# A change to a kernel

A Trainium2 kernel in raw Bass. Each change is traced through the code before it is run; then its result is given, and at the end why.

## The inputs

The reference program's inputs, by name, type and shape:

~~~text
L0_attn_x: float32 [4, 512, 256]
L0_attn_Wqk: float32 [256, 256]
L0_attn_bqk: float32 [256]
L0_attn_Wv: float32 [256, 256]
L0_attn_bv: float32 [256]
L0_attn_Wu: float32 [256, 256]
L0_attn_bu: float32 [256]
L0_attn_Wo: float32 [256, 256]
L0_attn_bo: float32 [256]
L0_attn_ln_g: float32 [256]
L0_attn_ln_b: float32 [256]
L0_ffn_gate_kernel: float32 [256, 8]
L0_ffn_w0_kernel: float32 [8, 256, 512]
L0_ffn_w1_kernel: float32 [8, 256, 512]
L0_ffn_wo_kernel: float32 [8, 512, 256]
~~~

## The kernel

This version passes the check below. Parts that the changes do not touch are left out, as marked.

~~~python
import concourse.bass as bass
from concourse import mybir
from contextlib import ExitStack
def linear_attention_then_top2_moe(nc, x, Wqk, bqk, Wv, bv, Wu, bu, Wo, bo, ln_g, ln_b, gate, w0, w1, wo, out):
    f32, f16, bf16, i32 = mybir.dt.float32, mybir.dt.float16, mybir.dt.bfloat16, mybir.dt.int32
    ALU, ACT, AX = mybir.AluOpType, mybir.ActivationFunctionType, mybir.AxisListType
    P = 128
    T, E = x.shape
    EXPERTS, _, MLP = w0.shape
    TILES = T // P
    PER = 4
    GROUPS = TILES // PER
    DH = 16
    KT = E // P
    MT = MLP // P
    EPS = 1e-5
    TOP = 2
    REGION = T + P
    SPARE = EXPERTS * REGION
    BLOCKS = (TOP * T + EXPERTS * (P - 1)) // P
    XW, WW, IW = 256.0, 256.0, 64.0
    HI, LO, COMB, TOK, ROW = 0, E // 2, E, E + EXPERTS, E + 16
    CH = 1024
    NCH = 3
    EW = NCH * CH
    sent = nc.dram_tensor("sent", (SPARE + P, ROW), f32).ap()
    ctx = ExitStack()
    with ctx:
        def sb(name, shape, dt):
            return ctx.enter_context(nc.sbuf_tensor(name, shape, dt))
        def pb(name, shape, dt):
            return ctx.enter_context(nc.psum_tensor(name, shape, dt))
        def sem(name):
            return ctx.enter_context(nc.semaphore(name))
        ident = sb("ident", [P, P], f32)
        ident16 = sb("ident16", [P, P], f16)
        before = sb("before", [P, P], bf16)
# ... lines 38 to 45 left out
        oneE = sb("oneE", [P, EXPERTS], f32)
        tokno = sb("tokno", [P, TILES], i32)
        padrows = sb("padrows", [P, ROW], f32)
        gamma = sb("gamma", [P, KT], f32)
        beta = sb("beta", [P, KT], f32)
        warm = sb("warm", [P, 1], f32)
        wcat = sb("wcat", [P, KT, 3 * E], f32)
        wout = sb("wout", [P, KT, E], f32)
        gatew = sb("gatew", [P, KT, EXPERTS], f32)
        bias3 = sb("bias3", [3, 4 * E], bf16)
        BC = 4 * E // P
        bcol = sb("bcol", [P, BC], f32)
        brest = sb("brest", [P, BC], f32)
        bparts = sb("bparts", [P, 3, BC], bf16)
        stage = sb("stage", [P, NCH, CH], f32)
        w_hi = sb("w_hi", [P, EXPERTS, EW], f16)
        w_lo = sb("w_lo", [P, EXPERTS, EW], f16)
        room = sb("room", [P, 2 * TILES * E], f32)
        xall = room[:, 0:TILES * E].rearrange("p (t e) -> p t e", e=E)
        uring = room[:, TILES * E:TILES * E + 8 * E].rearrange("p (t e) -> p t e", e=E)
        st1 = sb("st1", [P, TILES, 6], f32)
        mv1 = sb("mv1", [P, TILES, 2], f32)
        ve1 = sb("ve1", [P, TILES], f32)
        rs1 = sb("rs1", [P, TILES], f32)
        nm1 = sb("nm1", [P, TILES], f32)
        xn = sb("xn", [P, 2, E], f32)
        xT = sb("xT", [P, 2, KT, P], f32)
        eq = sb("eq", [P, 2, E], f32)
        th = sb("th", [P, 2, 2 * E], f32)
        q = sb("q", [P, 2, E], f32)
        vv = sb("vv", [P, 2, E], f32)
        QR = 8
        qT = sb("qT", [P, QR, KT * P], f32)
        kv = sb("kv", [P, 2, KT * P], f32)
        st2 = sb("st2", [P, QR, 6], f32)
        mv2 = sb("mv2", [P, QR, 2], f32)
        ve2 = sb("ve2", [P, QR], f32)
        rs2 = sb("rs2", [P, QR], f32)
        nm2 = sb("nm2", [P, QR], f32)
        on = sb("on", [P, 2, E], f32)
        onT = sb("onT", [P, KT * P], f32)
        yT = sb("yT", [P, 2, KT * P], f32)
        x2 = sb("x2", [P, PER, E], f32)
        st3 = sb("st3", [P, 2, 6], f32)
        mv3 = sb("mv3", [P, 2, 2], f32)
        ve3 = sb("ve3", [P, 2], f32)
        rs3 = sb("rs3", [P, 2], f32)
        z = sb("z", [P, 2, E], f32)
        zT = sb("zT", [P, KT * P], f32)
        rows = sb("rows", [P, QR, ROW], f32)
        lg = sb("lg", [P, PER, EXPERTS], f32)
        lg2 = sb("lg2", [P, PER, EXPERTS], f32)
        same = sb("same", [P, PER, EXPERTS], f32)
        first = sb("first", [P, PER, EXPERTS], f32)
        oh0 = sb("oh0", [P, PER, EXPERTS], f32)
        oh1 = sb("oh1", [P, PER, EXPERTS], f32)
        c0 = sb("c0", [P, PER, EXPERTS], f32)
        c1 = sb("c1", [P, PER, EXPERTS], f32)
        chosen = sb("chosen", [P, 2, PER, EXPERTS], bf16)
        sofar = sb("sofar", [P, 2, EXPERTS], bf16)
        inside = sb("inside", [P, EXPERTS], bf16)
        m0 = sb("m0", [P, PER], f32)
        m1 = sb("m1", [P, PER], f32)
        k0 = sb("k0", [P, PER], f32)
        dm = sb("dm", [P, PER], f32)
        ex = sb("ex", [P, PER], f32)
        p0 = sb("p0", [P, PER], f32)
        p1 = sb("p1", [P, PER], f32)
        place = sb("place", [P, PER, EXPERTS], f32)
        slots = sb("slots", [P, TOP, PER], f32)
        slots_i = sb("slots_i", [P, 3, TOP, PER], i32)
        count = sb("count", [P, EXPERTS], f32)
        nblk = sb("nblk", [P, EXPERTS], f32)
        ends = sb("ends", [P, EXPERTS], f32)
        padoff = sb("padoff", [P, EXPERTS], f32)
        bexp_i = sb("bexp_i", [P, BLOCKS], i32)
        boff_i = sb("boff_i", [P, BLOCKS], i32)
        padoff_i = sb("padoff_i", [P, EXPERTS], i32)
        at = [0]
        def cut(words):
            at[0] += words
            return room[:, at[0] - words:at[0]]
        SL = 4
        blk = [cut(ROW) for _ in range(SL)]
        sil = [cut(MLP) for _ in range(2)]
        inter = [cut(MLP) for _ in range(2)]
        xb = [cut(2 * KT * P // 2).bitcast(f16).rearrange("p (k t) -> p k t", t=P) for _ in range(2)]
        ih = [cut(MLP // 2).bitcast(f16).rearrange("p (k t) -> p k t", t=P) for _ in range(2)]
        il = [cut(MLP // 2).bitcast(f16).rearrange("p (k t) -> p k t", t=P) for _ in range(2)]
        ys = [cut(E) for _ in range(SL)]
        over = cut(EXPERTS * TILES).rearrange("p (e t) -> p e t", t=TILES)
        past = cut(BLOCKS * EXPERTS).rearrange("p (j e) -> p j e", e=EXPERTS)
        past2 = cut(BLOCKS * EXPERTS).rearrange("p (j e) -> p j e", e=EXPERTS)
        bexp = cut(BLOCKS)
        bstart = cut(BLOCKS)
        boff = cut(BLOCKS)
        assert at[0] <= 2 * TILES * E
        bank = [pb(f"bank{n}", [P, 512], f32) for n in range(8)]
        pVU = [bank[0][:, :], bank[1][:, :]]
        pQ = [bank[2][:, 0:E], bank[3][:, 0:E]]
        pXT = [bank[2][:, E:2 * E], bank[3][:, E:2 * E]]
        pKV = bank[4][:, 0:KT * P]
        pQT = pXT
        pO = [bank[5][:, 0:E]] * (TILES - PER) + [bank[n][:, 0:E] for n in range(PER)]
        pYT = bank[5][:, E:2 * E]
        pW = bank[6][:, 0:E]
        pZT = bank[7][:, 0:E]
        pG = bank[7][:, E:E + EXPERTS]
        pR = [bank[6][:, E:E + PER * EXPERTS]] + [bank[4][:, E:E + PER * EXPERTS]] * 4
        pC = bank[4][:, 400:400 + EXPERTS]
        pH0 = [bank[0][:, :], bank[2][:, :]]
        pH1 = [bank[1][:, :], bank[3][:, :]]
        pXB = bank[4][:, 0:KT * P].bitcast(f16).rearrange("p (k t) -> p k t", t=P)
        pIT = bank[5][:, :]
        pY = [bank[6][:, 0:E], bank[7][:, 0:E]]
        s_const = sem("s_const")
        s_xin = [sem(f"s_xin{g}") for g in range(GROUPS)]
        s_wA = sem("s_wA")
        s_wB = sem("s_wB")
        s_brow = sem("s_brow")
        s_warm = sem("s_warm")
        s_fill = sem("s_fill")
        s_bsplit = sem("s_bsplit")
        s_bias3 = sem("s_bias3")
        s_gb = sem("s_gb")
        s_gbh = sem("s_gbh")
        s_stage = [sem(f"s_stage{n}") for n in range(NCH)]
        s_whi = sem("s_whi")
        s_wlo = sem("s_wlo")
        s_st1 = sem("s_st1")
        s_mv1 = sem("s_mv1")
        s_ve1 = sem("s_ve1")
        s_rs1 = sem("s_rs1")
        s_xn = sem("s_xn")
        s_XT = sem("s_XT")
        s_xT = sem("s_xT")
        s_Q = sem("s_Q")
        s_V = sem("s_V")
        s_VU = sem("s_VU")
        s_exp = sem("s_exp")
        s_tanh = sem("s_tanh")
        s_em1 = sem("s_em1")
        s_q = sem("s_q")
        s_v = sem("s_v")
        s_u = sem("s_u")
        s_KV = sem("s_KV")
        s_QT = sem("s_QT")
        s_qT = sem("s_qT")
        s_kv = sem("s_kv")
        s_O = sem("s_O")
        s_st2 = sem("s_st2")
        s_mv2 = sem("s_mv2")
        s_ve2 = sem("s_ve2")
        s_rs2 = sem("s_rs2")
        s_nm2 = sem("s_nm2")
        s_on = sem("s_on")
        s_onT = sem("s_onT")
        s_y = sem("s_y")
        s_YT = sem("s_YT")
        s_W = sem("s_W")
        s_x2 = sem("s_x2")
        s_st3 = sem("s_st3")
        s_mv3 = sem("s_mv3")
        s_ve3 = sem("s_ve3")
        s_rs3 = sem("s_rs3")
        s_z = sem("s_z")
        s_hi = sem("s_hi")
        s_lo = sem("s_lo")
        s_ZT = sem("s_ZT")
        s_zT = sem("s_zT")
        s_G = sem("s_G")
        s_lg = sem("s_lg")
        s_route = sem("s_route")
        s_oh = sem("s_oh")
        s_meta = sem("s_meta")
        s_dm = sem("s_dm")
        s_ex = sem("s_ex")
        s_chosen = sem("s_chosen")
        s_sofar = sem("s_sofar")
        s_place = sem("s_place")
        s_R = sem("s_R")
        s_slots = sem("s_slots")
        s_sent = [sem(f"s_sent{n}") for n in range(QR)]
        s_store = [sem(f"s_store{n}") for n in range(PER)]
        s_spare = sem("s_spare")
        s_C = sem("s_C")
        s_padoff = sem("s_padoff")
        s_table = sem("s_table")
        s_padA = sem("s_padA")
        s_padS = sem("s_padS")
        s_blk = [sem(f"s_blk{n}") for n in range(SL)]
        s_XB = sem("s_XB")
        s_xb = sem("s_xb")
        s_H0 = sem("s_H0")
        s_H1 = sem("s_H1")
        s_sil = sem("s_sil")
        s_inter = sem("s_inter")
        s_IT = sem("s_IT")
        s_ih = sem("s_ih")
        s_il = sem("s_il")
        s_Y = sem("s_Y")
        s_ys = sem("s_ys")
        s_added = sem("s_added")
        block = ctx.enter_context(nc.Block())
        CONST_STEPS = 19
        def weights_of(part, e, c0_, n):
            return part[:, bass.ds(e, 1), c0_:c0_ + n].rearrange("p a n -> p (a n)")
        def chunk_source(e, c):
            return (w0, w1, wo)[c][e, :, :].rearrange("(k p) n -> p k n", p=P)
        def chunk_view(c):
            w = MLP if c < 2 else E
            return stage[:, c, :].rearrange("p (k n) -> p k n", n=w)
        GROUP = [(0, 4), (4, 4), (8, 4), (12, 4)]
        FIRST_STEP, STEPS = -1, TILES + 13
        NCHUNK = NCH * EXPERTS
        def live(i):
            return 0 <= i < TILES
        def chunks_of(i):
            each = [2] + [1] * 2 + [2, 1] * 3 + [1] * 4 + [0] * 2 + [1] * 7
            assert sum(each) == NCHUNK
            return range(sum(each[:i + 1]), sum(each[:i + 2]))
        def stats_of(i):
            j = i - 5
            return [j] if 0 <= j < TILES - PER else list(range(j, TILES)) if j == TILES - PER else []
        def routed(i, lag):
            for n, (t0, nt) in enumerate(GROUP):
                if t0 + nt - 1 == i - lag:
                    return n
            return None
        def group_of(tile):
            return max(n for n, (t0, _) in enumerate(GROUP) if t0 <= tile)
        @block.sync
        def _(sp):
            def load_x(g):
                sp.dma_start(xall[:, PER * g:PER * g + PER, :],
                             x[P * PER * g:P * PER * (g + 1), :].rearrange("(t p) e -> p t e", p=P)).then_inc(s_xin[g], 16)
            def load_stage(n):
                sp.dma_start(chunk_view(n), chunk_source(0, n)).then_inc(s_stage[n], 16)
            load_x(0)
            for n, src in enumerate((bqk, bv, bu, bo)):
                sp.dma_start(bcol[n * E // BC:(n + 1) * E // BC, :], src.rearrange("(p c) -> p c", c=BC)).then_inc(s_brow, 16)
# ... lines 287 to 315 left out
            sp.wait_ge(s_spare, 32)
            for n in range(QR):
                sp.wait_ge(s_sent[n], 16 * TOP * TILES // QR)
            def load(j, slot):
                off = sp.value_load(boff_i[0:1, bass.ds(j, 1)], min_val=0, max_val=SPARE)
                sp.dma_start(blk[slot], sent[bass.ds(off, P), :]).then_inc(s_blk[slot], 16)
# ... lines 322 to 332 left out
        def _(pool):
# ... lines 334 to 349 left out
            def ln1_scale(n):
                at_ = slice(PER * n, PER * n + PER)
                pool.wait_ge(s_ve1, n + 1)
                g.tensor_tensor(rs1[:, at_], ve1[:, at_], neghalf[:, 0:PER], ALU.pow).then_inc(s_rs1, 1)
                pool.wait_ge(s_rs1, 3 * n + 1)
                g.tensor_tensor(nm1[:, at_], mv1[:, at_, 0], rs1[:, at_], ALU.mult).then_inc(s_rs1, 1)
                pool.wait_ge(s_rs1, 3 * n + 2)
                g.tensor_scalar(nm1[:, at_], nm1[:, at_], -1.0, 1.0, ALU.mult, ALU.mult).then_inc(s_rs1, 1)
            ln1_scale(0)
            pool.wait_ge(s_const, 9)
# ... lines 360 to 369 left out
            g.iota(block128[:], [[P, BLOCKS]], base=0, channel_multiplier=0,
                   allow_small_or_imprecise_dtypes=True).then_inc(s_const, 1)
            g.iota(tokno[:], [[P, TILES]], base=0, channel_multiplier=1).then_inc(s_const, 1)
            g.memset(padrows[:], 0.0).then_inc(s_const, 1)
            pool.wait_ge(s_const, 17)
            g.iota(padrows[:, TOK:TOK + 1].bitcast(i32), [[0, 1]], base=T, channel_multiplier=1).then_inc(s_const, 1)
            g.memset(rows[:, :, TOK + 1:ROW], 0.0).then_inc(s_const, 1)
            g.dma_start(wout[:], Wo.rearrange("(k p) n -> p k n", p=P)).then_inc(s_wB, 16)
            g.dma_start(gatew[:], gate.rearrange("(k p) n -> p k n", p=P)).then_inc(s_wB, 16)
# ... lines 379 to 382 left out
            def send(i, c):
                for n, (t0, nt) in enumerate(GROUP):
                    per = 1 if t0 < 2 * PER else 2
                    first = per * (i - (t0 + nt + 11))
                    if 0 <= first < nt:
                        pool.wait_ge(s_slots, n + 1)
                        for k in range(first, first + per):
                            g.indirect_dma_start(sent, bass.IndirectOffsetOnAxis(slots_i[:, n % 3, c, k:k + 1], 0),
                                                 rows[:, (t0 + k) % QR, :], None).then_inc(s_sent[(t0 + k) % QR], 16)
            def scale(js):
                w, n = slice(js[0] % QR, js[0] % QR + len(js)), len(js)
                pool.wait_ge(s_mv2, js[-1] + 1)
                g.tensor_scalar(ve2[:, w], mv2[:, w, 1], 1.0, EPS, ALU.mult, ALU.add).then_inc(s_ve2, n)
                pool.wait_ge(s_ve2, js[-1] + 1)
                g.tensor_tensor(rs2[:, w], ve2[:, w], neghalf[:, 0:n], ALU.pow).then_inc(s_rs2, n)
                pool.wait_ge(s_rs2, js[-1] + 1)
                if n == 1:
                    g.tensor_scalar(nm2[:, w], mv2[:, w, 0], rs2[:, w], -1.0, ALU.mult, ALU.mult).then_inc(s_nm2, 1)
                else:
                    g.tensor_tensor(ve2[:, w], mv2[:, w, 0], rs2[:, w], ALU.mult).then_inc(s_ve2, n)
                    pool.wait_ge(s_ve2, js[-1] + 1 + n)
                    g.tensor_scalar(nm2[:, w], ve2[:, w], -1.0, 1.0, ALU.mult, ALU.mult).then_inc(s_nm2, n)
            for i in range(0, STEPS):
                if i in (1, 3):
                    ln1_scale((i + 3) // 2)
                if stats_of(i - 1) and i - 1 <= TILES:
                    scale(stats_of(i - 1))
                if live(i - 8):
                    n = (i - 8) % 2
                    pool.wait_ge(s_mv3, i - 7)
                    g.tensor_scalar(ve3[:, n:n + 1], mv3[:, n, 1:2], 1.0, EPS, ALU.mult, ALU.add).then_inc(s_ve3, 1)
                    pool.wait_ge(s_ve3, i - 7)
                    g.tensor_tensor(rs3[:, n:n + 1], ve3[:, n:n + 1], neghalf[:, 0:1], ALU.pow).then_inc(s_rs3, 1)
# ... lines 416 to 422 left out
            def add_block(j, slot, head):
                pool.wait_ge(s_ys, j + 1)
                if not head:
                    pool.wait_ge(s_added, 16 * j)
                pool.nop(nofuse=True)
                g.indirect_dma_start(out, bass.IndirectOffsetOnAxis(blk[slot][:, TOK:TOK + 1].bitcast(i32), 0),
                                     ys[slot], None, compute_op=ALU.add).then_inc(s_added, 16)
            add_block(0, 0, True)
            with pool.Fori(0, (BLOCKS - 3) // SL) as k:
# ... lines 432 to 436 left out
        def _(act):
# ... lines 438 to 442 left out
            def chunk_high(n):
                act.wait_ge(s_stage[n % NCH], 16 * (n // NCH + 1))
                a.activation(w_hi[:, n // NCH, n % NCH * CH:n % NCH * CH + CH], stage[:, n % NCH, :], ACT.Copy,
                             scale=WW).then_inc(s_whi, 1)
            def normalise(i):
                if live(i - 6):
                    j = i - 6
                    act.wait_ge(s_nm2, j + 1)
                    a.activation(on[:, i % 2, :], pO[j], ACT.Identity, scale=rs2[:, j % QR:j % QR + 1],
                                 bias=nm2[:, j % QR:j % QR + 1]).then_inc(s_on, 1)
            def widen(i):
                if live(i - 6):
                    if i == 6:
                        act.wait_ge(s_gbh, 2)
                    else:
                        act.wait_ge(s_y, i - 6)
                    act.wait_ge(s_YT, i - 5)
                    for k in range(KT):
                        a.activation(onT[:, k * P:(k + 1) * P], pYT[:, k * P:(k + 1) * P], ACT.Identity,
                                     scale=gamma[:, k:k + 1], bias=beta[:, k:k + 1]).then_inc(s_onT, 1)
            def evacuate_z(i):
                if live(i - 9):
                    act.wait_ge(s_ZT, i - 8)
                    a.activation(zT[:], pZT, ACT.Copy).then_inc(s_zT, 1)
                n = routed(i, 11)
                if n is not None:
                    act.wait_ge(s_dm, n + 1)
                    a.activation(ex[:, 0:GROUP[n][1]], dm[:, 0:GROUP[n][1]], ACT.Exp).then_inc(s_ex, 1)
            for i in range(FIRST_STEP, STEPS):
                if i > TILES + 1:
                    normalise(i)
                if live(i - 9):
                    if i - 9 >= QR:
                        act.wait_ge(s_sent[(i - 9) % QR], 16 * TOP)
                    act.wait_ge(s_z, i - 8)
                    a.activation(rows[:, (i - 9) % QR, HI:HI + E // 2].bitcast(f16), z[:, (i - 9) % 2, :], ACT.Copy,
                                 scale=XW).then_inc(s_hi, 1)
                if live(i):
                    act.wait_ge(s_Q, i + 1)
                    a.activation(eq[:, i % 2, :], pQ[i % 2], ACT.Exp).then_inc(s_exp, 1)
                if live(i - 1):
                    act.wait_ge(s_QT, i)
                    a.activation(qT[:, (i - 1) % QR, :], pQT[(i - 1) % 2], ACT.Copy).then_inc(s_qT, 1)
                if live(i + 1):
                    act.wait_ge(s_rs1, 3 * ((i + 1) // PER + 1))
# ... lines 488 to 511 left out
            def step(j, par):
                act.wait_ge(s_H0, j + 1)
                a.activation(sil[par], pH0[par], ACT.Silu, scale=1.0 / (XW * WW)).then_inc(s_sil, 1)
                act.wait_ge(s_IT, j + 1)
                a.activation(ih[par].rearrange("p k t -> p (k t)"), pIT, ACT.Copy).then_inc(s_ih, 1)
# ... lines 517 to 523 left out
        def _(dve):
            v = nc.vector
            def ln1_stats(grp):
                dve.wait_ge(s_xin[grp], 16)
                for i in range(PER * grp, PER * grp + PER):
                    v.bn_stats(st1[:, i, :], xall[:, i, :]).then_inc(s_st1, 1)
                for i in range(PER * grp, PER * grp + PER):
                    dve.wait_ge(s_st1, i + 1)
                    v.bn_aggr(mv1[:, i, :], st1[:, i, :]).then_inc(s_mv1, 1)
                dve.wait_ge(s_mv1, PER * grp + PER)
                v.tensor_scalar(ve1[:, PER * grp:PER * grp + PER], mv1[:, PER * grp:PER * grp + PER, 1], EPS, None,
                                ALU.add).then_inc(s_ve1, 1)
            ln1_stats(0)
            dve.wait_ge(s_brow, 64)
            v.tensor_copy(bparts[:, 0, :], bcol[:]).then_inc(s_bsplit, 1)
            dve.wait_ge(s_bsplit, 1)
            v.tensor_tensor(brest[:], bcol[:], bparts[:, 0, :], ALU.subtract).then_inc(s_bsplit, 1)
            dve.wait_ge(s_bsplit, 2)
            v.tensor_copy(bparts[:, 1, :], brest[:]).then_inc(s_bsplit, 1)
            dve.wait_ge(s_bsplit, 3)
            v.tensor_tensor(bcol[:], brest[:], bparts[:, 1, :], ALU.subtract).then_inc(s_bsplit, 1)
            dve.wait_ge(s_bsplit, 4)
            v.tensor_copy(bparts[:, 2, :], bcol[:]).then_inc(s_bsplit, 1)
            v.memset(ones16[:], 1.0).then_inc(s_fill, 1)
            v.memset(sofar[:], 0.0).then_inc(s_fill, 1)
            v.memset(oneE[:], 1.0).then_inc(s_fill, 1)
            dve.wait_ge(s_fill, 3)
            def chunk_low(n):
                dve.wait_ge(s_whi, n + 1)
                at_ = slice(n % NCH * CH, n % NCH * CH + CH)
                v.scalar_tensor_tensor(w_lo[:, n // NCH, at_], stage[:, n % NCH, :], WW, w_hi[:, n // NCH, at_],
                                       ALU.mult, ALU.subtract).then_inc(s_wlo, 1)
            chain = [0]
            def link(ins):
                chain[0] += 1
                ins.then_inc(s_route, 1)
                dve.wait_ge(s_route, chain[0])
            def wide(small, nt):
                return small.unsqueeze(2).to_broadcast([P, nt, EXPERTS])
            def route_best(n):
                nt = GROUP[n][1]
                w = slice(0, nt)
                link(v.tensor_reduce(m0[:, w], lg[:, w], AX.X, ALU.max))
                link(v.tensor_tensor(same[:, w], lg[:, w], wide(m0[:, w], nt), ALU.is_equal))
                link(v.tensor_tensor(first[:, w], same[:, w], desc[:, w], ALU.mult))
                link(v.tensor_reduce(k0[:, w], first[:, w], AX.X, ALU.max))
                v.tensor_tensor(oh0[:, w], first[:, w], wide(k0[:, w], nt), ALU.is_equal).then_inc(s_oh, 1)
            def route_second(n):
                nt = GROUP[n][1]
                w = slice(0, nt)
                dve.wait_ge(s_oh, 2 * n + 1)
                link(v.scalar_tensor_tensor(lg2[:, w], oh0[:, w], -3.0e38, lg[:, w], ALU.mult, ALU.add))
                link(v.tensor_reduce(m1[:, w], lg2[:, w], AX.X, ALU.max))
                v.tensor_tensor(dm[:, w], m1[:, w], m0[:, w], ALU.subtract).then_inc(s_dm, 1)
                link(v.tensor_tensor(same[:, w], lg2[:, w], wide(m1[:, w], nt), ALU.is_equal))
                link(v.tensor_tensor(first[:, w], same[:, w], desc[:, w], ALU.mult))
                link(v.tensor_reduce(k0[:, w], first[:, w], AX.X, ALU.max))
                v.tensor_tensor(oh1[:, w], first[:, w], wide(k0[:, w], nt), ALU.is_equal).then_inc(s_oh, 1)
            def route_count(n):
                nt = GROUP[n][1]
                dve.wait_ge(s_oh, 2 * n + 2)
                v.tensor_tensor(chosen[:, n % 2, 0:nt], oh0[:, 0:nt], oh1[:, 0:nt], ALU.add).then_inc(s_chosen, 1)
                dve.wait_ge(s_chosen, n + 1)
                with nc.allow_low_precision("counts up to 16 are exact in bf16"):
                    link(v.tensor_reduce(inside[:], chosen[:, n % 2, 0:nt].rearrange("p t e -> p e t"), AX.X, ALU.add))
                v.tensor_tensor(sofar[:, 1 - n % 2], sofar[:, n % 2], inside[:], ALU.add).then_inc(s_sofar, 1)
            def route_weights(n):
                t0, nt = GROUP[n]
                w = slice(0, nt)
                r = slice(t0 % QR, t0 % QR + nt)
                dve.wait_ge(s_ex, n + 1)
                link(v.tensor_scalar(dm[:, w], ex[:, w], 1.0, None, ALU.add))
                link(v.reciprocal(p0[:, w], dm[:, w]))
                v.tensor_tensor(c0[:, w], oh0[:, w], wide(p0[:, w], nt), ALU.mult)
                link(v.tensor_tensor(p1[:, w], ex[:, w], p0[:, w], ALU.mult))
                link(v.tensor_tensor(c1[:, w], oh1[:, w], wide(p1[:, w], nt), ALU.mult))
                v.tensor_tensor(rows[:, r, COMB:COMB + EXPERTS], c0[:, w], c1[:, w], ALU.add)
                v.tensor_copy(rows[:, r, TOK].bitcast(i32), tokno[:, t0:t0 + nt]).then_inc(s_meta, 1)
            def route_places(n):
                nt = GROUP[n][1]
                w = slice(0, nt)
                if n >= 3:
                    for t in range(GROUP[n - 3][0], sum(GROUP[n - 3])):
                        dve.wait_ge(s_sent[t % QR], 16 * TOP * (t // QR + 1))
                dve.wait_ge(s_meta, n + 1)
                dve.wait_ge(s_R, n + 1)
                v.tensor_tensor(place[:, w], pR[n][:, 0:nt * EXPERTS].rearrange("p (t e) -> p t e", e=EXPERTS),
                                region0[:, w], ALU.add).then_inc(s_place, 1)
                dve.wait_ge(s_place, n + 1)
                v.tensor_tensor(c0[:, w], place[:, w], oh0[:, w], ALU.mult)
                link(v.tensor_tensor(c1[:, w], place[:, w], oh1[:, w], ALU.mult))
                v.tensor_reduce(slots[:, 0, w], c0[:, w], AX.X, ALU.add)
                link(v.tensor_reduce(slots[:, 1, w], c1[:, w], AX.X, ALU.add))
                v.tensor_copy(slots_i[:, n % 3, :, w], slots[:, :, w]).then_inc(s_slots, 1)
            ln1_stats(1)
            for n in chunks_of(FIRST_STEP):
                chunk_low(n)
            def take_stats(i):
                for j in stats_of(i):
                    dve.wait_ge(s_O, j + 1)
                    v.bn_stats(st2[:, j % QR, :], pO[j]).then_inc(s_st2, 1)
                for j in stats_of(i):
                    dve.wait_ge(s_st2, j + 1)
                    v.bn_aggr(mv2[:, j % QR, :], st2[:, j % QR, :]).then_inc(s_mv2, 1)
            def times_u(i):
                if live(i - 6):
                    dve.wait_ge(s_onT, KT * (i - 5))
                    v.tensor_tensor(yT[:, i % 2, :], onT[:], uring[:, (i - 6) % 8, :], ALU.mult).then_inc(s_y, 1)
            def cut_kv(i):
                if i % PER == 0 and 0 < i <= TILES:
                    dve.wait_ge(s_KV, i)
                    v.tensor_tensor(kv[:, (i // PER - 1) % 2, :], pKV, headmask[:], ALU.mult).then_inc(s_kv, 1)
            for i in range(0, STEPS):
                best = routed(i, 10)
                places = routed(i, 11)
                if i == 1:
                    dve.wait_ge(s_const, CONST_STEPS)
                    dve.wait_ge(s_gb, 16 * 2 * KT)
                    v.tensor_scalar(gamma[:], gamma[:], 0.5, None, ALU.mult).then_inc(s_gbh, 1)
                    v.tensor_scalar(beta[:], beta[:], 0.5, None, ALU.mult).then_inc(s_gbh, 1)
                if live(i - 10):
                    dve.wait_ge(s_G, i - 9)
                    t0 = GROUP[group_of(i - 10)][0]
                    v.tensor_copy(lg[:, i - 10 - t0, :], pG).then_inc(s_lg, 1)
                if live(i - 8):
                    if i - 8 >= PER:
                        dve.wait_ge(s_store[(i - 8) % PER], 16 * ((i - 8) // PER))
                    dve.wait_ge(s_W, i - 7)
                    if routed(i - 1, 11) == 0:
                        dve.wait_ge(s_R, 1)
                    v.tensor_tensor(x2[:, (i - 8) % PER, :], pW, xall[:, i - 8, :], ALU.add).then_inc(s_x2, 1)
                if i - 1 <= TILES:
                    take_stats(i - 1)
                if live(i - 8):
                    dve.wait_ge(s_x2, i - 7)
                    v.bn_stats(st3[:, i % 2, :], x2[:, (i - 8) % PER, :]).then_inc(s_st3, 1)
                if live(i - 9):
                    dve.wait_ge(s_hi, i - 8)
                    r = (i - 9) % QR
                    v.scalar_tensor_tensor(rows[:, r, LO:LO + E // 2].bitcast(f16), z[:, (i - 9) % 2, :], XW,
                                           rows[:, r, HI:HI + E // 2].bitcast(f16), ALU.mult, ALU.subtract).then_inc(s_lo, 1)
                if live(i - 8):
                    dve.wait_ge(s_st3, i - 7)
                    v.bn_aggr(mv3[:, i % 2, :], st3[:, i % 2, :]).then_inc(s_mv3, 1)
                if live(i):
                    dve.wait_ge(s_exp, i + 1)
                    v.tensor_scalar(eq[:, i % 2, :], eq[:, i % 2, :], 1.0, -1.0, ALU.min, ALU.add).then_inc(s_em1, 1)
                if live(i):
                    dve.wait_ge(s_em1, i + 1)
                    v.scalar_tensor_tensor(q[:, i % 2, :], pQ[i % 2], 0.0, eq[:, i % 2, :], ALU.max, ALU.add).then_inc(s_q, 1)
                if i > TILES:
                    times_u(i)
                if i == TILES:
                    cut_kv(i)
                if live(i - 8):
                    dve.wait_ge(s_rs3, i - 7)
                    v.tensor_scalar(z[:, i % 2, :], x2[:, (i - 8) % PER, :], mv3[:, i % 2, 0:1], rs3[:, i % 2:i % 2 + 1],
                                    ALU.subtract, ALU.mult).then_inc(s_z, 1)
                if i == TILES + 1:
                    take_stats(i)
                if best is not None:
                    dve.wait_ge(s_lg, i - 9)
                    route_best(best)
                if best is not None:
                    route_second(best)
                if best is not None:
                    route_count(best)
                if places is not None:
                    route_weights(places)
                for n in chunks_of(i - 1) if i > 0 else []:
                    chunk_low(n)
                if places == len(GROUP) - 1:
                    dve.wait_ge(s_C, 1)
                    link(v.tensor_copy(count[:], pC))
                    v.tensor_tensor(padoff_i[:], count[:], region0[:, 0, :], ALU.add).then_inc(s_padoff, 1)
                if places is not None and places > 0:
                    route_places(places)
                if i in (1, 3):
                    ln1_stats((i + 3) // 2)
                if live(i):
                    dve.wait_ge(s_tanh, i + 1)
                    v.scalar_tensor_tensor(vv[:, i % 2, :], th[:, i % 2, 0:E], 1.0, pVU[i % 2][:, 0:E], ALU.add, ALU.mult)\
                     .then_inc(s_v, 1)
                    v.scalar_tensor_tensor(uring[:, i % 8, :], th[:, i % 2, E:2 * E], 1.0, pVU[i % 2][:, E:2 * E], ALU.add,
                                           ALU.mult).then_inc(s_u, 1)
                if i <= TILES:
                    times_u(i)
                if places == 0:
                    route_places(places)
                if i < TILES:
                    cut_kv(i)
            BE = [P, BLOCKS, EXPERTS]
            link(v.tensor_tensor(over, count[:].unsqueeze(2).to_broadcast([P, EXPERTS, TILES]), thresholds[:], ALU.is_gt))
            link(v.tensor_reduce(nblk[:], over, AX.X, ALU.add))
            link(v.tensor_tensor_scan(ends[:], oneE[:], nblk[:], 0.0, ALU.mult, ALU.add))
            link(v.tensor_tensor(past, ends[:].unsqueeze(1).to_broadcast(BE), blockno[:], ALU.is_le))
            link(v.tensor_reduce(bexp, past, AX.X, ALU.add))
            link(v.tensor_tensor(past2, past, nblk[:].unsqueeze(1).to_broadcast(BE), ALU.mult))
            link(v.tensor_reduce(bstart, past2, AX.X, ALU.add))
            link(v.scalar_tensor_tensor(boff, bstart, -float(P), block128[:], ALU.mult, ALU.add))
            link(v.scalar_tensor_tensor(boff, bexp, float(REGION), boff, ALU.mult, ALU.add))
            link(v.tensor_scalar(boff_i[:], boff, float(SPARE), None, ALU.min))
            link(v.tensor_scalar(bexp_i[:], bexp, float(EXPERTS - 1), None, ALU.min))
            dve.sem_inc(s_table, 1)
            def rows_turned(j, par):
                dve.wait_ge(s_XB, j + 1)
                v.tensor_copy(xb[par], pXB).then_inc(s_xb, 1)
            def step(j, slot, head, tail):
                par = slot % 2
                dve.wait_ge(s_sil, j + 1)
                dve.wait_ge(s_H1, j + 1)
                v.scalar_tensor_tensor(inter[par], pH1[par], IW / (XW * WW), sil[par], ALU.mult, ALU.mult)\
                 .then_inc(s_inter, 1)
                if not tail:
                    rows_turned(j + 1, 1 - par)
                if not head:
                    weigh(j - 1, (slot - 1) % SL)
                dve.wait_ge(s_ih, j + 1)
                dve.wait_ge(s_IT, j + 1)
                v.tensor_tensor(il[par].rearrange("p k t -> p (k t)"), pIT, ih[par].rearrange("p k t -> p (k t)"),
                                ALU.subtract).then_inc(s_il, 1)
            def weigh(j, slot):
                e = dve.value_load(bexp_i[0:1, bass.ds(j, 1)], min_val=0, max_val=EXPERTS - 1)
                dve.wait_ge(s_Y, j + 1)
                v.tensor_scalar(ys[slot], pY[slot % 2], blk[slot][:, bass.ds(COMB + e, 1)], 1.0 / (IW * WW),
                                ALU.mult, ALU.mult).then_inc(s_ys, 1)
            rows_turned(0, 0)
            step(0, 0, True, False)
            with dve.Fori(0, (BLOCKS - 3) // SL) as k:
                for r in range(SL):
                    step(SL * k + 1 + r, (1 + r) % SL, False, False)
            step(BLOCKS - 2, (BLOCKS - 2) % SL, False, False)
            step(BLOCKS - 1, (BLOCKS - 1) % SL, False, True)
            weigh(BLOCKS - 1, (BLOCKS - 1) % SL)
        @block.tensor
        def _(pe):
            m = nc.tensor
            pe.wait_ge(s_const, 7)
            def turn(dst, src, done):
                for k in range(KT):
                    mm = m.transpose(dst[:, k * P:(k + 1) * P], src[:, k * P:(k + 1) * P], ident[:])
                mm.then_inc(done, 1)
            def project(dst, lhs, w, c0_, n, done):
                m.matmul(dst, ones16[0:3, :], bias3[:, c0_:c0_ + n], start=True, stop=False)
                for k in range(KT):
                    mm = m.matmul(dst, lhs[:, k, :], w[:, k, :], start=False, stop=(k == KT - 1))
                mm.then_inc(done, 1)
            def turn_y(i):
                if live(i - 6):
                    pe.wait_ge(s_on, i - 5)
                    turn(pYT, on[:, i % 2, :], s_YT)
            def q_kv(i):
                for j in stats_of(i):
                    pe.wait_ge(s_kv, j // PER + 1)
                    pe.wait_ge(s_qT, j + 1)
# ... lines 779 to 784 left out
                    for k in range(KT):
                        kc = slice(k * P, (k + 1) * P)
                        mm = m.matmul(pO[j][:, kc], qT[:, j % QR, kc], kv[:, j // PER % 2, kc], start=True, stop=True)
                    mm.then_inc(s_O, 1)
            def turn_z(i):
                if live(i - 9):
                    pe.wait_ge(s_z, i - 8)
                    if live(i - 10):
                        pe.wait_ge(s_lg, i - 9)
                    turn(pZT, z[:, (i - 9) % 2, :], s_ZT)
            def add_kv(i):
                if live(i - 1):
                    j = i - 1
                    pe.wait_ge(s_v, i)
                    if j % PER == 0 and j > 0:
                        pe.wait_ge(s_kv, j // PER)
                    for k in range(KT):
                        kc = slice(k * P, (k + 1) * P)
                        mm = m.matmul(pKV[:, kc], q[:, j % 2, kc], vv[:, j % 2, kc], start=(j % PER == 0 and k == 0),
                                      stop=(j % PER == PER - 1), skip_group_check=True)
                    mm.then_inc(s_KV, 1)
            def wo_product(i):
                if live(i - 7):
                    if i == 7:
                        pe.wait_ge(s_wB, 32)
                    pe.wait_ge(s_y, i - 6)
                    if live(i - 8):
                        pe.wait_ge(s_x2, i - 7)
                    if routed(i - 1, 11) == 0:
                        pe.wait_ge(s_place, 1)
                    project(pW, yT[:, (i - 7) % 2, :].rearrange("p (k t) -> p k t", t=P), wout, 3 * E, E, s_W)
            def ranks(i):
                n = routed(i, 11)
                if n == 0:
                    pe.wait_ge(s_const, CONST_STEPS)
                if n is not None:
                    nt = GROUP[n][1]
                    pe.wait_ge(s_chosen, n + 1)
                    if n > 0:
# ... lines 824 to 835 left out
                    mm.then_inc(s_R, 1)
                if n == len(GROUP) - 1:
                    pe.wait_ge(s_sofar, n + 1)
                    m.matmul(pC, ones16[:], sofar[:, len(GROUP) % 2], start=True, stop=True).then_inc(s_C, 1)
            for i in range(FIRST_STEP, STEPS):
                if live(i):
# ... lines 842 to 893 left out
            def turn_rows(j, slot, uses):
                pe.wait_ge(s_blk[slot], 16 * uses)
                r16 = blk[slot][:, 0:E].bitcast(f16)
                for k in range(2 * KT):
                    mm = m.transpose(pXB[:, k, :], r16[:, k * P:(k + 1) * P], ident16[:])
                mm.then_inc(s_XB, 1)
            def three(dst, pairs, done):
                last = len(pairs) * 3 - 1
                n = 0
                for hi, lo_, wh, wl in pairs:
                    for l, r in ((hi, wh), (hi, wl), (lo_, wh)):
                        mm = m.matmul(dst, l, r, start=(n == 0), stop=(n == last))
                        n += 1
                mm.then_inc(done, 1)
            def up(j, slot, e):
                par = slot % 2
                pe.wait_ge(s_xb, j + 1)
                for c, dst, done in ((0, pH0[par], s_H0), (1, pH1[par], s_H1)):
                    three(dst, [(xb[par][:, k, :], xb[par][:, KT + k, :],
                                 weights_of(w_hi, e, c * CH + k * MLP, MLP), weights_of(w_lo, e, c * CH + k * MLP, MLP))
                                for k in range(KT)], done)
            def turn_inter(j, slot):
                par = slot % 2
                pe.wait_ge(s_inter, j + 1)
                for k in range(MT):
                    mm = m.transpose(pIT[:, k * P:(k + 1) * P], inter[par][:, k * P:(k + 1) * P], ident[:])
                mm.then_inc(s_IT, 1)
            def down(j, slot, e):
                par = slot % 2
                pe.wait_ge(s_il, j + 1)
                three(pY[par], [(ih[par][:, k, :], il[par][:, k, :], weights_of(w_hi, e, 2 * CH + k * E, E),
                                 weights_of(w_lo, e, 2 * CH + k * E, E)) for k in range(MT)], s_Y)
            def expert_of(j):
                return pe.value_load(bexp_i[0:1, bass.ds(j, 1)], min_val=0, max_val=EXPERTS - 1)
            def step(j, slot, uses, e_last, e, ahead, head=False):
                up(j, slot, e)
                if uses is not None:
                    turn_rows(j + 1, (slot + 1) % SL, uses)
                if not head:
                    down(j - 1, (slot - 1) % SL, expert_of(j - 1) if e_last is None else e_last)
                e_next = expert_of(j + 1) if ahead else None
                turn_inter(j, slot)
                return e_next
            pe.wait_ge(s_table, 1)
            pe.wait_ge(s_wlo, NCH * EXPERTS)
            turn_rows(0, 0, 1)
            step(0, 0, 1, None, expert_of(0), False, head=True)
            with pe.Fori(0, (BLOCKS - 3) // SL) as k:
                e_last, e = None, expert_of(SL * k + 1)
                for r in range(SL):
                    e_last, e = e, step(SL * k + 1 + r, (1 + r) % SL, k + (r + 2) // SL + 1, e_last, e, r < SL - 1)
            e_last, e = None, expert_of(BLOCKS - 2)
            e_last, e = e, step(BLOCKS - 2, (BLOCKS - 2) % SL, (BLOCKS - 1) // SL + 1, e_last, e, True)
            step(BLOCKS - 1, (BLOCKS - 1) % SL, None, e_last, e, False)
            down(BLOCKS - 1, (BLOCKS - 1) % SL, e)
_INS = ['x', 'Wqk', 'bqk', 'Wv', 'bv', 'Wu', 'bu', 'Wo', 'bo', 'ln_g', 'ln_b']
_FFN = ['gate_kernel', 'w0_kernel', 'w1_kernel', 'wo_kernel']
def kernel(**inputs):
# ... lines 952 to 957 left out
    for name in ['L0_attn_' + n for n in _INS] + ['L0_ffn_' + n for n in _FFN]:
# ... lines 959 to 963 left out
        args.append(nc.dram_tensor("in_" + name, a.shape, _mybir.dt.from_np(a.dtype), kind="ExternalInput").ap())
    out = nc.dram_tensor("out_0", (batch * seq + 128, width), _mybir.dt.float32, kind="ExternalOutput").ap()
# ... lines 966 to 969 left out
~~~

## The check

Each version is built for the chip and then run in the instruction-level simulator with its race detector on. The run must end, and the outputs must be finite and agree with the reference within bounds. A version can fail by a data race, a semaphore race, a deadlock, NaN or inf, wrong values, a read of memory that it has not written, or a refusal by the build. The simulator fills memory that was never written with NaN and refuses most reads of bytes that still belong to an earlier tile.

## Change 1, to the kernel above

~~~diff
--- before.py
+++ after.py
@@ -111,6 +111,8 @@
         ex = sb("ex", [P, PER], f32)
         p0 = sb("p0", [P, PER], f32)
         p1 = sb("p1", [P, PER], f32)
+        h0 = sb("h0", [P, PER, EXPERTS], f32)
+        h1 = sb("h1", [P, PER, EXPERTS], f32)
         place = sb("place", [P, PER, EXPERTS], f32)
         slots = sb("slots", [P, TOP, PER], f32)
         slots_i = sb("slots_i", [P, 3, TOP, PER], i32)
@@ -217,7 +219,6 @@
         s_lg = sem("s_lg")
         s_route = sem("s_route")
         s_oh = sem("s_oh")
-        s_meta = sem("s_meta")
         s_dm = sem("s_dm")
         s_ex = sem("s_ex")
         s_chosen = sem("s_chosen")
@@ -587,33 +588,29 @@
                 with nc.allow_low_precision("counts up to 16 are exact in bf16"):
                     link(v.tensor_reduce(inside[:], chosen[:, n % 2, 0:nt].rearrange("p t e -> p e t"), AX.X, ALU.add))
                 v.tensor_tensor(sofar[:, 1 - n % 2], sofar[:, n % 2], inside[:], ALU.add).then_inc(s_sofar, 1)
-            def route_weights(n):
+            def route_rows(n):
                 t0, nt = GROUP[n]
                 w = slice(0, nt)
                 r = slice(t0 % QR, t0 % QR + nt)
+                if n >= 3:
+                    for t in range(GROUP[n - 3][0], sum(GROUP[n - 3])):
+                        dve.wait_ge(s_sent[t % QR], 16 * TOP * (t // QR + 1))
                 dve.wait_ge(s_ex, n + 1)
                 link(v.tensor_scalar(dm[:, w], ex[:, w], 1.0, None, ALU.add))
                 link(v.reciprocal(p0[:, w], dm[:, w]))
-                v.tensor_tensor(c0[:, w], oh0[:, w], wide(p0[:, w], nt), ALU.mult)
-                link(v.tensor_tensor(p1[:, w], ex[:, w], p0[:, w], ALU.mult))
-                link(v.tensor_tensor(c1[:, w], oh1[:, w], wide(p1[:, w], nt), ALU.mult))
-                v.tensor_tensor(rows[:, r, COMB:COMB + EXPERTS], c0[:, w], c1[:, w], ALU.add)
-                v.tensor_copy(rows[:, r, TOK].bitcast(i32), tokno[:, t0:t0 + nt]).then_inc(s_meta, 1)
-            def route_places(n):
-                nt = GROUP[n][1]
-                w = slice(0, nt)
-                if n >= 3:
-                    for t in range(GROUP[n - 3][0], sum(GROUP[n - 3])):
-                        dve.wait_ge(s_sent[t % QR], 16 * TOP * (t // QR + 1))
-                dve.wait_ge(s_meta, n + 1)
                 dve.wait_ge(s_R, n + 1)
                 v.tensor_tensor(place[:, w], pR[n][:, 0:nt * EXPERTS].rearrange("p (t e) -> p t e", e=EXPERTS),
                                 region0[:, w], ALU.add).then_inc(s_place, 1)
+                v.tensor_tensor(c0[:, w], oh0[:, w], wide(p0[:, w], nt), ALU.mult)
+                link(v.tensor_tensor(p1[:, w], ex[:, w], p0[:, w], ALU.mult))
                 dve.wait_ge(s_place, n + 1)
-                v.tensor_tensor(c0[:, w], place[:, w], oh0[:, w], ALU.mult)
-                link(v.tensor_tensor(c1[:, w], place[:, w], oh1[:, w], ALU.mult))
-                v.tensor_reduce(slots[:, 0, w], c0[:, w], AX.X, ALU.add)
-                link(v.tensor_reduce(slots[:, 1, w], c1[:, w], AX.X, ALU.add))
+                v.tensor_tensor(h0[:, w], place[:, w], oh0[:, w], ALU.mult)
+                v.tensor_tensor(h1[:, w], place[:, w], oh1[:, w], ALU.mult)
+                link(v.tensor_tensor(c1[:, w], oh1[:, w], wide(p1[:, w], nt), ALU.mult))
+                v.tensor_reduce(slots[:, 0, w], h0[:, w], AX.X, ALU.add)
+                v.tensor_tensor(rows[:, r, COMB:COMB + EXPERTS], c0[:, w], c1[:, w], ALU.add)
+                v.tensor_copy(rows[:, r, TOK].bitcast(i32), tokno[:, t0:t0 + nt])
+                link(v.tensor_reduce(slots[:, 1, w], h1[:, w], AX.X, ALU.add))
                 v.tensor_copy(slots_i[:, n % 3, :, w], slots[:, :, w]).then_inc(s_slots, 1)
             ln1_stats(1)
             for n in chunks_of(FIRST_STEP):
@@ -688,8 +685,6 @@
                     route_second(best)
                 if best is not None:
                     route_count(best)
-                if places is not None:
-                    route_weights(places)
                 for n in chunks_of(i - 1) if i > 0 else []:
                     chunk_low(n)
                 if places == len(GROUP) - 1:
@@ -697,7 +692,7 @@
                     link(v.tensor_copy(count[:], pC))
                     v.tensor_tensor(padoff_i[:], count[:], region0[:, 0, :], ALU.add).then_inc(s_padoff, 1)
                 if places is not None and places > 0:
-                    route_places(places)
+                    route_rows(places)
                 if i in (1, 3):
                     ln1_stats((i + 3) // 2)
                 if live(i):
@@ -709,7 +704,7 @@
                 if i <= TILES:
                     times_u(i)
                 if places == 0:
-                    route_places(places)
+                    route_rows(places)
                 if i < TILES:
                     cut_kv(i)
             BE = [P, BLOCKS, EXPERTS]
~~~

### Trace

1. Hunks in order.
 - SBUF gains `h0` and `h1`, each `[P, PER, EXPERTS]` f32.
 - Semaphore `s_meta` goes.
 - `route_weights` and `route_places` become one `route_rows`. The `s_sent` waits come first, then `s_ex`, `dm`, `p0`, `s_R`, `place` (PSUM `pR[n]`), `c0`, `p1`, `h0`, `h1`, `c1`, `slots`, `rows` COMB and TOK, and `slots_i`.
 - The call `route_weights(places)` before the chunk loop goes.
 - `route_places` becomes `route_rows` for groups above 0, after the `count`/`padoff_i` code.
 - `route_rows` is called for group 0 near the step's end.

2. Names and space.
 - `s_meta` was incremented only by the TOK copy and waited on only in `route_places`, in printed lines. Both are removed. Its declaration is gone too. Left-out lines cannot be checked for it.
 - `NCHUNK = NCH * EXPERTS` must equal the sum of `each`: 2+2+9+4+0+7 = 24, so EXPERTS = 8. `h0` and `h1` are 4\*8\*4 = 128 bytes each, 256 in all.
 - Sizes, with 16 tiles and E = 256, MLP = 512 (the sizes that fill CH = 1024):
   - `room` 32768, `w_hi`+`w_lo` 98304, `stage` 12288: 143360.
   - `wcat` 6144, `wout` 2048, `gatew` 64, `bias3` 2048: 153664.
   - `th` 4096, `xn`/`xT`/`eq`/`q`/`vv` 10240, `qT` 8192: 176192.
   - `kv`, `on`, `onT`, `yT`, `x2`, `z`, `zT` 14336: 190528.
   - `rows` 8704, `padrows` 1088, `ident`/`ident16`/`before` 1024: 201344.
 - The printed small tensors add about 3 KB. The constants in lines 38 to 45 are not shown, so the exact total cannot be formed. The names used later (`headmask`, `blockno`, `thresholds`, `desc`, `region0`) suggest 3 to 4 KB. That gives about 208000 bytes against about 212800, and 256 bytes should fit.

3. Does each new read on the Vector queue have a completed producer? The Trainium skill (VectorE) warns that the DRAIN does not make a same-engine read-after-write safe, and that a semaphore or one intervening DVE op removes the stale read. `link` increments `s_route` and waits for `chain[0]`. Group 0:
 - `link(dm)`, then `link(reciprocal(p0))`: `p0` is complete.
 - `place` incs `s_place` to 1. `c0` reads `oh0` and `p0`, both settled.
 - `link(p1)` reads `ex` and `p0`. Its wait comes after `place` and `c0` in a strict FIFO engine.
 - `dve.wait_ge(s_place, n + 1)` wants 1 and meets exactly the `place` increment. `h0` and `h1` then read a finished `place`.
 - `link(c1)` reads `p1`, linked. Its wait also stands behind `h0` and `h1`.
 - `slots[:, 0]` reads `h0`, on the far side of that wait.
 - The COMB add reads `c0`, ahead of two linked ops, and `c1`, linked itself.
 - `link(slots[:, 1])` reads `h1`, and its wait comes after `slots[:, 0]`, COMB and TOK.
 - `slots_i` reads both halves of `slots` after that link.
 No pair is left adjacent without a wait.

4. Can the unlinked `c0` be overtaken? The Trainium skill (PSUM) describes the VectorE queue as strict FIFO. `c0` is followed by linked `p1` and linked `c1` before its reader.

5. Does a send read `rows` too early? `send` waits for `s_slots >= n + 1`, incremented by `slots_i`. Before that copy is issued, the wait of the linked `slots[:, 1]` stands behind COMB and TOK. The old `s_meta` wait therefore has a replacement. For group 0 the sends begin at pool step 0+4+11 = 15, one step after `route_rows(0)` at i = 14. HI and LO are covered by the DVE waits on `s_hi` and by earlier links, in tile order.

6. Can COMB/TOK overwrite rows that an older send still reads?
 - Groups 0 and 1 (slots 0-3, 4-7) are first uses; Pool's memset covers only `TOK + 1:ROW`, and its `s_const` step lies under the DVE wait for 19 at i = 1.
 - Group 2 (tiles 8-11) reuses slots 0-3. ACT waits `s_sent[(i - 9) % QR] >= 32` before HI, and DVE waits `s_hi` before LO. At i = 22 DVE has waited `s_hi` for tile 11 in step 20, so the old sends are done.
 - Group 3 reuses slots 4-7 at i = 26, after tile 15's `s_hi` at i = 24.

7. `slots_i` uses `n % 3`, so group 3 rewrites index 0. Its guard, `s_sent[0..3] >= 32`, now comes at the top of `route_rows(3)`, still ahead of the copy. Could tile 8-11 increments meet that 32 in place of tile 0-3's? Those sends follow ACT's wait at 32, so 32 is already reached by tiles 0-3 alone.

8. Are `ex`, `dm`, `oh0` and `oh1` still intact at the later position? Best and second for group n run at lag 10 and weights at lag 11: i = 13/14, 17/18, 21/22, 25/26. Group 0's call at the end of step 14 precedes step 17. `dm` is overwritten only after `s_ex >= n + 1`, when ACT has read it. The next `ex` write waits for `s_dm` n+2, raised by DVE behind all of this. `c0` and `c1` have no other user now.

9. PSUM. `pR[0]` is in bank 6. `wo_product(15)` waits `s_place >= 1`, and `place` still carries that increment. DVE at i = 15 waits `s_R` before reading `pW`. `pR[1..3]` are in bank 4. `add_kv` ends at i = 16, before step 18. For group 3, `count` reads `pC` after `s_C`, and `route_rows(3)` reads `pR[3]` after that. Lines 824 to 835 of `ranks` are hidden, but `s_place` still rises once per group after the same `s_R` wait.

10. Deadlock? `route_rows(0)` needs `s_ex` 1 (ACT step 14, fed by `s_dm` at DVE step 13) and `s_R` 1 (PE step 14, fed by `s_chosen`). The old pair needed both too, and the `s_ex` wait now falls later in the step, so DVE blocks later than before. At i = 26 `s_padoff` no longer stands behind `s_ex`. The `s_sent` waits concern sends of steps 15 to 18, which need `s_slots` 1, long given. No cycle appears. `s_route` loses one increment per group, and `chain` counts them in Python, so values agree.

11. Legality and values. `h0`/`h1` are SBUF f32, all operands start at partition 0, and `place` takes one PSUM input. The `slots` sums still select place × one-hot. COMB is still p0·oh0 + p1·oh1.

12. Weighing. No fault was met. The riskiest access is the COMB/TOK write to `rows` without its own semaphore. It is closed by `link(v.tensor_reduce(slots[:, 1, w], h1[:, w], AX.X, ALU.add))` ahead of the `s_slots` increment. Residual doubt lies in the hidden constants' space. The forecast is a pass.

Verdict before the run: it passes the check (chance of passing: 93 in 100).

### Result

The version passed the check.

## Why change 1 passed

A near version failed with a data race:

~~~text
PsumBankConflict: PSUM bank conflict (core 0): DVE READ(bank4) and the earlier PE WRITE(bank4) both use PSUM bank 4, partitions 0-31, and nothing orders them: the earlier instruction is PE instruction #497 and engine DVE is only synchronized with PE instructions through #496.
Prior Instruction I-3067 :  PE Matmult wait:S[s_sofar]>=4 out=[dt.float32@bank4_set+400:[[512, 128], [1, 8]]] in=[dt.bfloat16@sofar_set:[[16, 128], [1, 8]], dt.bfloat16@ones16_set:[[128, 128], [1, 128]]] start_tensor_calc=True stop_tensor_calc=True tile_size=(128, 128) tile_position=(0, 0)  update:S[s_C]++1
[cut]
~~~

From that version to this one:

~~~diff
--- before.py
+++ after.py
@@ -686,6 +686,4 @@
                 if best is not None:
                     route_count(best)
-                if places is not None and places > 0:
-                    route_rows(places)
                 for n in chunks_of(i - 1) if i > 0 else []:
                     chunk_low(n)
@@ -694,4 +692,6 @@
                     link(v.tensor_copy(count[:], pC))
                     v.tensor_tensor(padoff_i[:], count[:], region0[:, 0, :], ALU.add).then_inc(s_padoff, 1)
+                if places is not None and places > 0:
+                    route_rows(places)
                 if i in (1, 3):
                     ln1_stats((i + 3) // 2)
~~~

The place most easily broken is group 3 at i = 26. `pR[3]` (columns 256 to 287) and `pC` (columns 400 to 407) both lie in bank 4. PE writes the ranks, increments `s_R`, then waits `s_sofar` and writes `pC` with `s_C`. DVE's `s_R` wait for 4 covers the ranks only.

In the printed version `dve.wait_ge(s_C, 1)` stands ahead of `route_rows(3)`, so the `place` read of `pR[3]` and the copy of `pC` both follow PE's rank writes and its `pC` write to bank 4. The kernel before the change had `route_places` in the same spot.

The near version called `route_rows` before `chunk_low` and that wait. Its message names the PE write at `bank4_set+400`, with `update:S[s_C]++1`, as PE instruction #497, with DVE synchronized only through #496. The DVE instruction is cut off. It is likely the `place` read of `pR[3]`, with #496 likely the matmul that increments `s_R`.

The message states the ordering rule. The Trainium skill's PSUM page agrees: two engines collide by bank and quadrant, disjoint columns included. Groups 1 and 2 also use bank 4, but the `pC` matmul is issued only for the last group and waits `s_sofar` for 4, so no `pC` write is near them. How the near version would behave on a chip: not run.

The trace in hindsight. The forecast was right. Step 9 decided it, with "`count` reads `pC` after `s_C`, and `route_rows(3)` reads `pR[3]` after that", though it did not say that a `pC` write beside that read would be a bank conflict. Step 12 ranked the `rows` write as riskiest instead.

The recount gives 24 chunks, 201344 bytes, sends of group 0 at steps 15 to 18, and five links in place of six.

Step 2 estimated the unprinted constants, and step 9 passed over the left-out part of `ranks`. The pass settles that the build found space and that the checker saw no race or deadlock in the hidden lines.

To carry over. When a PSUM read is moved or merged into another routine, check that a wait still covers every other engine's write to that bank, including a later write to other columns that the read's own semaphore does not count.
